# Synchronisation of the tensor engine with the weight loads in a hand-scheduled Sinkhorn, attention and mixture-of-experts kernel

A Trainium2 kernel in raw Bass, reviewed for correctness before it was run.

## The reference

~~~python
import numpy as np
import jax
import jax.numpy as jnp
def _softmax(x, axis=-1):
    return jax.nn.softmax(x, axis=axis)
def _gelu(x):
    return jax.nn.gelu(x, approximate=True)
def _silu(x):
    return jax.nn.silu(x)
def _sigmoid(x):
    return jax.nn.sigmoid(x)
def _layernorm(x, axis=-1, eps=1e-05):
    m = jnp.mean(x, axis=axis, keepdims=True)
    v = jnp.var(x, axis=axis, keepdims=True)
    return (x - m) / jnp.sqrt(v + eps)
def _scatter_add(tgt, idx, src, axis=0):
    return tgt.at[idx].add(src)
def _segment_sum(src, seg, n):
    return jax.ops.segment_sum(src, seg, n)
kernel_name = 'mk_adaln_attn_ffn_d1_seqx_r8_38aae3'
def setup_inputs(seed: int=0):
    np.random.seed(seed)
    _w = jnp.asarray
    def _rec_inputs():
        import jax
        import jax.numpy as jnp
        _rk = jax.random.key(seed)
        x = 0.5 + 0.2886 * jax.random.normal(jax.random.fold_in(_rk, 1), (8, 128, 128), jnp.float32)
        _lenS = 128 - jax.random.randint(jax.random.fold_in(_rk, 7), (8,), 0, max(1, 128 // 4) + 1, jnp.int32)
        _lenS2 = 128 - jax.random.randint(jax.random.fold_in(_rk, 8), (8,), 0, max(1, 128 // 4) + 1, jnp.int32)
        fside_BxS_0 = jax.random.uniform(jax.random.fold_in(_rk, 11), (8, 128), jnp.float32, 0.0, 0.999994)
        cond_1024 = jax.random.uniform(jax.random.fold_in(_rk, 12), (8, 128), jnp.float32, 0.0, 0.999943)
        return (x, fside_BxS_0, cond_1024)
    x, fside_BxS_0, cond_1024 = _rec_inputs()
    def _L0_cond_setup():
        import jax, jax.numpy as jnp
        import numpy as np
        MU = 0.1
        TOL = 1e-09
        ITERS = 30
        EPS = 1e-12
        def _sinkhorn(M, r, c):
            K = jnp.exp(-M / MU)
            K = K / jnp.maximum(K.sum(axis=(-2, -1), keepdims=True), EPS)
            r_ = r[..., None]
            c_ = c[..., None]
            u0 = r_
            u_prev0 = jnp.ones_like(u0)
            v0 = jnp.zeros_like(c_)
            def step(carry, _):
                u, u_prev, v = carry
                diff = jnp.sqrt(jnp.sum((u - u_prev) ** 2, axis=-1))
                active = jnp.max(diff) > TOL
                v_new = c_ / jnp.maximum(jnp.einsum('bnm,bnk->bmk', K, u), EPS)
                u_new = r_ / jnp.maximum(jnp.einsum('bnm,bmk->bnk', K, v_new), EPS)
                u2 = jnp.where(active, u_new, u)
                v2 = jnp.where(active, v_new, v)
                up2 = jnp.where(active, u, u_prev)
                return ((u2, up2, v2), None)
            (u, _, v), _ = jax.lax.scan(step, (u0, u_prev0, v0), None, length=ITERS + 1)
            P = u * K * jnp.swapaxes(v, -2, -1)
            return P
        key = jax.random.key(seed)
        k1, k2, k3 = jax.random.split(key, 3)
        B, N, Nc = (32, 128, 128)
        M = jax.random.uniform(k1, (B, N, Nc), dtype=jnp.float32)
        r = jax.random.uniform(k2, (B, N), dtype=jnp.float32)
        c = jax.random.uniform(k3, (B, Nc), dtype=jnp.float32)
        return {'M': M, 'r': r, 'c': c}
    _L0_cond_all = _L0_cond_setup()
    _L0_cond_in = {k: v for k, v in _L0_cond_all.items() if k in ()}
    del _L0_cond_all
    def _L0_attn_setup():
        import jax, jax.numpy as jnp
        import numpy as np
        HEAD_NUM = 16
        key = jax.random.key(seed)
        ks = jax.random.split(key, 9)
        B, S, D = (4, 256, 128)
        def xavier(k, shape):
            limit = jnp.sqrt(6.0 / (shape[0] + shape[1]))
            return jax.random.uniform(k, shape, jnp.float32, -limit, limit)
        return {'x': jax.random.normal(ks[0], (B, S, D), jnp.float32), 'Wq': xavier(ks[1], (D, D)), 'bq': jnp.zeros((D,), jnp.float32), 'Wk': xavier(ks[2], (D, D)), 'bk': jnp.zeros((D,), jnp.float32), 'Wv': xavier(ks[3], (D, D)), 'bv': jnp.zeros((D,), jnp.float32), 'Wo': xavier(ks[4], (D, D)), 'bo': jnp.zeros((D,), jnp.float32)}
    _L0_attn_all = _L0_attn_setup()
    _L0_attn_in = {k: v for k, v in _L0_attn_all.items() if k in ('Wq', 'bq', 'Wk', 'bk', 'Wv', 'bv', 'Wo', 'bo')}
    del _L0_attn_all
    def _L0_cond2_setup():
        import jax, jax.numpy as jnp
        import numpy as np
        import math
        IN_F = 128
        OUT_F = 128
        B = 16
        L = 512
        key = jax.random.key(seed)
        k1, k2, k3 = jax.random.split(key, 3)
        Efou = jax.random.normal(k1, (B, L, IN_F), dtype=jnp.float32)
        y = jax.random.normal(k2, (B, IN_F), dtype=jnp.float32)
        weight = jax.random.normal(k3, (1, OUT_F, IN_F, 1), dtype=jnp.float32)
        return {'Efou': Efou, 'y': y, 'weight': weight}
    _L0_cond2_all = _L0_cond2_setup()
    _L0_cond2_in = {k: v for k, v in _L0_cond2_all.items() if k in ('weight',)}
    del _L0_cond2_all
    def _L0_ffn_setup():
        import jax, jax.numpy as jnp
        import numpy as np
        H = 128
        I = 256
        E = 8
        B, S = (2, 512)
        EPS = 1e-05
        INIT = 0.02
        def _layernorm(x, w, b):
            mu = jnp.mean(x, axis=-1, keepdims=True)
            var = jnp.mean(jnp.square(x - mu), axis=-1, keepdims=True)
            return (x - mu) * jax.lax.rsqrt(var + EPS) * w + b
        key = jax.random.key(seed)
        ks = jax.random.split(key, 9)
        return {'hidden_states': jax.random.normal(ks[0], (B, S, H), jnp.float32), 'ln_w': jnp.ones((H,), jnp.float32), 'ln_b': jnp.zeros((H,), jnp.float32), 'router_w': jax.random.normal(ks[1], (H, E), jnp.float32) * INIT, 'gate_w': jax.random.normal(ks[2], (E, H, I), jnp.float32) * INIT, 'up_w': jax.random.normal(ks[3], (E, H, I), jnp.float32) * INIT, 'down_w': jax.random.normal(ks[4], (E, I, H), jnp.float32) * INIT, 'sh_gate': jax.random.normal(ks[5], (H, I), jnp.float32) * INIT, 'sh_up': jax.random.normal(ks[6], (H, I), jnp.float32) * INIT, 'sh_down': jax.random.normal(ks[7], (I, H), jnp.float32) * INIT}
    _L0_ffn_all = _L0_ffn_setup()
    _L0_ffn_in = {k: v for k, v in _L0_ffn_all.items() if k in ('ln_w', 'ln_b', 'router_w', 'gate_w', 'up_w', 'down_w', 'sh_gate', 'sh_up', 'sh_down')}
    del _L0_ffn_all
    return {'x': x, 'fside_BxS_0': fside_BxS_0, 'cond_1024': cond_1024, 'L0_attn_Wq': _L0_attn_in['Wq'], 'L0_attn_bq': _L0_attn_in['bq'], 'L0_attn_Wk': _L0_attn_in['Wk'], 'L0_attn_bk': _L0_attn_in['bk'], 'L0_attn_Wv': _L0_attn_in['Wv'], 'L0_attn_bv': _L0_attn_in['bv'], 'L0_attn_Wo': _L0_attn_in['Wo'], 'L0_attn_bo': _L0_attn_in['bo'], 'L0_cond2_weight': _L0_cond2_in['weight'], 'L0_ffn_ln_w': _L0_ffn_in['ln_w'], 'L0_ffn_ln_b': _L0_ffn_in['ln_b'], 'L0_ffn_router_w': _L0_ffn_in['router_w'], 'L0_ffn_gate_w': _L0_ffn_in['gate_w'], 'L0_ffn_up_w': _L0_ffn_in['up_w'], 'L0_ffn_down_w': _L0_ffn_in['down_w'], 'L0_ffn_sh_gate': _L0_ffn_in['sh_gate'], 'L0_ffn_sh_up': _L0_ffn_in['sh_up'], 'L0_ffn_sh_down': _L0_ffn_in['sh_down']}
def reference(x, fside_BxS_0, cond_1024, L0_attn_Wq, L0_attn_bq, L0_attn_Wk, L0_attn_bk, L0_attn_Wv, L0_attn_bv, L0_attn_Wo, L0_attn_bo, L0_cond2_weight, L0_ffn_ln_w, L0_ffn_ln_b, L0_ffn_router_w, L0_ffn_gate_w, L0_ffn_up_w, L0_ffn_down_w, L0_ffn_sh_gate, L0_ffn_sh_up, L0_ffn_sh_down):
    import jax
    import jax.numpy as jnp
    def _L0_cond_ref(M, r, c):
        import jax, jax.numpy as jnp
        import numpy as np
        MU = 0.1
        TOL = 1e-09
        ITERS = 30
        EPS = 1e-12
        def _sinkhorn(M, r, c):
            K = jnp.exp(-M / MU)
            K = K / jnp.maximum(K.sum(axis=(-2, -1), keepdims=True), EPS)
            r_ = r[..., None]
            c_ = c[..., None]
            u0 = r_
            u_prev0 = jnp.ones_like(u0)
            v0 = jnp.zeros_like(c_)
            def step(carry, _):
                u, u_prev, v = carry
                diff = jnp.sqrt(jnp.sum((u - u_prev) ** 2, axis=-1))
                active = jnp.max(diff) > TOL
                v_new = c_ / jnp.maximum(jnp.einsum('bnm,bnk->bmk', K, u), EPS)
                u_new = r_ / jnp.maximum(jnp.einsum('bnm,bmk->bnk', K, v_new), EPS)
                u2 = jnp.where(active, u_new, u)
                v2 = jnp.where(active, v_new, v)
                up2 = jnp.where(active, u, u_prev)
                return ((u2, up2, v2), None)
            (u, _, v), _ = jax.lax.scan(step, (u0, u_prev0, v0), None, length=ITERS + 1)
            P = u * K * jnp.swapaxes(v, -2, -1)
            return P
        return _sinkhorn(M, r, c)
    def _L0_attn_ref(x, Wq, bq, Wk, bk, Wv, bv, Wo, bo):
        import jax, jax.numpy as jnp
        import numpy as np
        HEAD_NUM = 16
        B, S, D = x.shape
        H = HEAD_NUM
        hd = D // H
        def proj(W, b):
            return (x @ W.T + b).reshape(B, S, H, hd).transpose(0, 2, 1, 3)
        Q, K, V = (proj(Wq, bq), proj(Wk, bk), proj(Wv, bv))
        scale = 1.0 / jnp.sqrt(jnp.float32(hd))
        scores = jnp.einsum('bhqd,bhkd->bhqk', Q, K) * scale
        attn = jax.nn.softmax(scores, axis=-1)
        out = jnp.einsum('bhqk,bhkd->bhqd', attn, V)
        out = out.transpose(0, 2, 1, 3).reshape(B, S, D)
        return out @ Wo.T + bo
    def _L0_cond2_ref(Efou, y, weight):
        import jax, jax.numpy as jnp
        import numpy as np
        import math
        IN_F = 128
        OUT_F = 128
        B = 16
        L = 512
        b, img_size, in_f = Efou.shape
        out_f = weight.shape[1]
        scale = 1.0 / math.sqrt(in_f)
        w = scale * weight[:, :, :, 0] * y[:, None, :]
        dnorm = jax.lax.rsqrt(jnp.sum(w * w, axis=2, keepdims=True) + 1e-08)
        w = w * dnorm
        E = Efou.reshape(b, in_f, img_size)
        x = jnp.einsum('boi,bil->bol', w, E)
        return x.reshape(b, img_size, out_f)
    def _L0_ffn_ref(hidden_states, ln_w, ln_b, router_w, gate_w, up_w, down_w, sh_gate, sh_up, sh_down):
        import jax, jax.numpy as jnp
        import numpy as np
        H = 128
        I = 256
        E = 8
        B, S = (2, 512)
        EPS = 1e-05
        INIT = 0.02
        def _layernorm(x, w, b):
            mu = jnp.mean(x, axis=-1, keepdims=True)
            var = jnp.mean(jnp.square(x - mu), axis=-1, keepdims=True)
            return (x - mu) * jax.lax.rsqrt(var + EPS) * w + b
        b, s, h = hidden_states.shape
        normed = _layernorm(hidden_states, ln_w, ln_b)
        xf = normed.reshape(-1, h)
        logits = xf @ router_w
        top_idx = jnp.argmax(logits, axis=-1)
        top_score = jax.nn.sigmoid(jnp.max(logits, axis=-1))
        def body(acc, ew):
            g, u, d, e = ew
            w = jnp.where(top_idx == e, top_score, 0.0)[:, None]
            xe = xf * w
            hmid = jax.nn.silu(xe @ g) * (xe @ u)
            return (acc + hmid @ d, None)
        routed, _ = jax.lax.scan(body, jnp.zeros_like(xf), (gate_w, up_w, down_w, jnp.arange(E)))
        shared = jax.nn.silu(xf @ sh_gate) * (xf @ sh_up) @ sh_down
        moe_out = (routed + shared).reshape(b, s, h)
        return hidden_states + moe_out
    x = x + _L0_attn_ref(_L0_cond_ref(x, fside_BxS_0, cond_1024), L0_attn_Wq, L0_attn_bq, L0_attn_Wk, L0_attn_bk, L0_attn_Wv, L0_attn_bv, L0_attn_Wo, L0_attn_bo)
    x = x + _L0_ffn_ref(_L0_cond2_ref(x, cond_1024, L0_cond2_weight), L0_ffn_ln_w, L0_ffn_ln_b, L0_ffn_router_w, L0_ffn_gate_w, L0_ffn_up_w, L0_ffn_down_w, L0_ffn_sh_gate, L0_ffn_sh_up, L0_ffn_sh_down)
    return x
_drawn_inputs = setup_inputs
def setup_inputs(seed=0):
    import zlib
    import numpy as np
    out = dict(_drawn_inputs(seed))
    spreads = {'L0_attn_bq': (0.0, 0.8),
     'L0_attn_bk': (0.0, 0.8),
     'L0_attn_bv': (0.0, 0.1),
     'L0_attn_bo': (0.0, 0.1),
     'L0_ffn_ln_w': (1.0, 0.6),
     'L0_ffn_ln_b': (0.0, 0.8)}
    factors = {'fside_BxS_0': 8.0,
     'L0_attn_Wq': 8.0,
     'L0_attn_Wk': 8.0,
     'L0_attn_Wv': 7.265,
     'L0_ffn_router_w': 8.0,
     'L0_ffn_gate_w': 8.0,
     'L0_ffn_up_w': 8.0,
     'L0_ffn_down_w': 8.0,
     'L0_ffn_sh_gate': 5.335,
     'L0_ffn_sh_up': 5.244,
     'L0_ffn_sh_down': 5.268}
    for name, (base, spread) in spreads.items():
        noise = np.random.default_rng([zlib.crc32(name.encode()), seed]).standard_normal(out[name].shape)
        drawn = base * np.exp(spread * noise) if base else spread * noise
        out[name] = jnp.asarray(drawn.astype(out[name].dtype))
    for name, factor in factors.items():
        out[name] = (out[name] * factor).astype(out[name].dtype)
    return out
~~~

## The kernel before

This version failed with a data race:

~~~text
RaceCondition: Single-core race (core 0)
READ(wqT_sb) without proper synchronization with prior op WRITE(wqT_sb) that updates w_in to 16, but this READ only waited on w_in >= 0. The prior op is SDMA packets on HWDGE queue of SP (qSPDynamicHW) engines 0,1,2,3,4,5,6,7,8,9,10,11,12,13,14,15 (#5 on engine 0).
Prior Instruction I-57 :  SP DMACopy out=[dt.float32@wqT_sb_set:[[128, 128], [1, 128]]] in=[dt.float32@wqT_dram_set:[[128, 128], [1, 128]]] queue=qSPDynamicHW mode=Copy oob_is_err=True cce_op=AluOpType.bypass single_packet=False ant_dge_precooked=True  update:S[w_in]+=16
Current Instruction I-570 :  PE Matmult wait:S[plan_ready]>=4 out=[dt.float32@bank0_set:[[512, 128], [1, 512]]] in=[dt.float32@planT_set:[[1024, 128], [1, 512]], dt.float32@wqT_sb_set:[[128, 128], [1, 128]]] start_tensor_calc=True stop_tensor_calc=True tile_size=(128, 128) tile_position=(0, 0)  update:S[proj_mm]++1
~~~

~~~python
from contextlib import ExitStack
import numpy as np
import concourse.bass as bass
from concourse import mybir
F32 = mybir.dt.float32
BF16 = mybir.dt.bfloat16
I32 = mybir.dt.int32
ALU = mybir.AluOpType
ACT = mybir.ActivationFunctionType
AX = mybir.AxisListType
P = 128
B = 8
H = 16
HD = P // H
HG = 4
G = H // HG
HB = B // 2
E = 8
FF = 256
FC = FF // P
NT = 512
STEPS = 31
MU = 0.1
TOL = 1e-9
EPS = 1e-12
LN_EPS = 1e-5
DN_EPS = 1e-8
def adaln_attn_ffn(nc, x, xT, r, c, wqT, wkT, wvT, woT, bias_cols, bo, modT, router, gate_up, down, out):
    with ExitStack() as ctx:
        def sb(name, shape, dt=F32):
            return ctx.enter_context(nc.sbuf_tensor(name, shape, dt))
        def sem(name):
            return ctx.enter_context(nc.semaphore(name))
        x_sb = sb("x_sb", [P, B, P])
        xT_sb = sb("xT_sb", [P, B, P])
        r_sb = sb("r_sb", [P, B])
        c_sb = sb("c_sb", [P, B])
        wqT_sb = sb("wqT_sb", [P, P])
        wkT_sb = sb("wkT_sb", [P, P])
        wvT_sb = sb("wvT_sb", [P, P])
        woT_sb = sb("woT_sb", [P, P])
        cols = sb("cols", [P, 5])
        bo_row = sb("bo_row", [P, P])
        modT_sb = sb("modT_sb", [P, P])
        router_sb = sb("router_sb", [P, E])
        gu_sb = sb("gu_sb", [P, E + 1, 2 * FF])
        down_sb = sb("down_sb", [P, E + 1, FC, P])
        ident = sb("ident", [P, P])
        ones = sb("ones", [P, P])
        head_of = sb("head_of", [P, H])
        quad = sb("quad", [P, HG])
        bias_q = sb("bias_q", [P, HG + 1])
        bias_k = sb("bias_k", [P, HG])
        pick = sb("pick", [B * E, B * E, P], BF16)
        order = sb("order", [P, E])
        kr = sb("kr", [P, B, P])
        kcT = sb("kcT", [P, B, P])
        rowsum = sb("rowsum", [P, B])
        total = sb("total", [P, B])
        inv_total = sb("inv_total", [P, B])
        rs = sb("rs", [P, B])
        cs = sb("cs", [P, B])
        inv = sb("inv", [P, 2, B])
        kept = sb("kept", [P, 2, B])
        clamped = sb("clamped", [P, 2, B])
        u_now = sb("u_now", [P, B])
        u_prev = sb("u_prev", [P, B])
        u_diff = sb("u_diff", [P, B])
        moved = sb("moved", [P, B])
        moved_any = sb("moved_any", [P, 1])
        active = sb("active", [P, 1])
        diag = sb("diag", [P, B, P])
        vcol = sb("vcol", [P, B])
        planT = sb("planT", [P, B, P])
        qT = sb("qT", [P, B, P])
        kT_head = sb("kT_head", [P, HG, B, P])
        v9 = sb("v9", [P, B, H, HD + 1])
        neg_max = sb("neg_max", [P, 2, HG])
        shifted = sb("shifted", [P, 2, HG, P])
        probs = sb("probs", [P, 2, HG, P])
        probsT = sb("probsT", [P, 2, HG, P])
        inv_den = sb("inv_den", [P, H])
        o_sb = sb("o_sb", [P, P])
        oT_sb = sb("oT_sb", [P, P])
        x2 = sb("x2", [P, B, P])
        wmodT = sb("wmodT", [P, B, P])
        mod_sq = sb("mod_sq", [P, P])
        c_sq = sb("c_sq", [P, B])
        dnorm = sb("dnorm", [P, B])
        h_sb = sb("h_sb", [P, B, P])
        stats = sb("stats", [P, B, 6])
        mv = sb("mv", [P, B, 2])
        rstd = sb("rstd", [P, B])
        xn = sb("xn", [P, B, P])
        xfT = sb("xfT", [P, B, P])
        best = sb("best", [P, B])
        hit = sb("hit", [P, B, E])
        hit2 = sb("hit2", [P, B, E])
        first = sb("first", [P, B])
        score = sb("score", [P, B])
        gate = sb("gate", [P, B, E])
        gateT = sb("gateT", [B * E, P], F32)
        gateT3 = sb("gateT3", [B * E, 3, P], BF16)
        gate_rest = sb("gate_rest", [B * E, 2, P])
        xeT = sb("xeT", [P, 2, NT])
        silu = sb("silu", [P, 2, NT])
        hmid = sb("hmid", [P, 2, NT])
        moeT = sb("moeT", [P, B, P])
        y_sb = sb("y_sb", [P, B, P])
        bank = [ctx.enter_context(nc.psum_tensor(f"bank{i}", [P, 512], F32)) for i in range(8)]
        xt_in = sem("xt_in")
        x_in = sem("x_in")
        small_in = sem("small_in")
        w_in = sem("w_in")
        ffn_in = sem("ffn_in")
        const_made = sem("const_made")
        const2_made = sem("const2_made")
        exp_done = sem("exp_done")
        total_mm = sem("total_mm")
        dve_step = sem("dve_step")
        kernels_made = sem("kernels_made")
        w_mm = [sem(f"w_mm{i}") for i in range(2)]
        z_mm = [sem(f"z_mm{i}") for i in range(2)]
        clamp_done = sem("clamp_done")
        iw_ready = [sem(f"iw_ready{i}") for i in range(2)]
        iz_ready = [sem(f"iz_ready{i}") for i in range(2)]
        u_taken = sem("u_taken")
        pool_step = sem("pool_step")
        moved_ready = sem("moved_ready")
        moved_mm = sem("moved_mm")
        any_done = sem("any_done")
        active_done = sem("active_done")
        diag_ready = sem("diag_ready")
        plan_mm = sem("plan_mm")
        plan_ready = sem("plan_ready")
        proj_mm = sem("proj_mm")
        qk_act = sem("qk_act")
        k_dve = sem("k_dve")
        v_ready = sem("v_ready")
        bias_made = sem("bias_made")
        mod_ready = sem("mod_ready")
        norm_in = sem("norm_in")
        norm_sqrt = sem("norm_sqrt")
        kept_done = sem("kept_done")
        commit_open = sem("commit_open")
        flags_open = sem("flags_open")
        s_mm = sem("s_mm")
        max_done = sem("max_done")
        shift_done = sem("shift_done")
        prob_done = sem("prob_done")
        pt_mm = sem("pt_mm")
        pt_ready = sem("pt_ready")
        o_mm = sem("o_mm")
        tail_mm = sem("tail_mm")
        tail_sb = sem("tail_sb")
        act_tail = sem("act_tail")
        dn_mm = sem("dn_mm")
        ln_mm = sem("ln_mm")
        ln_sb = sem("ln_sb")
        logit_mm = sem("logit_mm")
        score_exp = sem("score_exp")
        gate_ready = sem("gate_ready")
        gateT_mm = sem("gateT_mm")
        gate3_ready = sem("gate3_ready")
        mask_mm = sem("mask_mm")
        xe_ready = sem("xe_ready")
        gu_mm = sem("gu_mm")
        silu_done = sem("silu_done")
        hmid_ready = sem("hmid_ready")
        down_mm = sem("down_mm")
        moe_sb = sem("moe_sb")
        moe_mm = sem("moe_mm")
        y_ready = sem("y_ready")
        out_done = sem("out_done")
        block = ctx.enter_context(nc.Block())
        N_SMALL = 4
        N_W = 6
        def evac(act, t):
            act.wait_ge(pt_mm, t + 1)
            if t >= 2:
                act.wait_ge(o_mm, t - 1)
            nc.scalar.activation(probsT[:, t % 2], bank[2 + t % 2][:], ACT.Copy).then_inc(pt_ready, 1)
        def down_product(pe, mm, k):
            e, half, ch = k // (2 * FC), k // FC % 2, k % FC
            pe.wait_ge(hmid_ready, k + 1)
            mm(bank[6 + half][:], down_sb[:, e, ch, :], hmid[:, k % 2, :], start=(e == 0 and ch == 0),
               stop=(e == E and ch == FC - 1)).then_inc(down_mm, 1)
        @block.sync
        def _(sp):
            sp.dma_start(x_sb[:], x.rearrange("b n m -> n b m")).then_inc(x_in, 16)
            for t, s in ((r_sb, r), (c_sb, c), (cols, bias_cols), (modT_sb, modT)):
                sp.dma_start(t[:], s).then_inc(small_in, 16)
            for t, s in ((wqT_sb, wqT), (wkT_sb, wkT), (wvT_sb, wvT), (woT_sb, woT), (router_sb, router)):
                sp.dma_start(t[:], s).then_inc(w_in, 16)
            sp.dma_start(bo_row[:], bo.partition_broadcast(P)).then_inc(w_in, 16)
            sp.dma_start(gu_sb[:], gate_up).then_inc(ffn_in, 16)
            sp.dma_start(down_sb[:], down).then_inc(ffn_in, 16)
            for b in range(B):
                sp.wait_ge(y_ready, b + 1)
                sp.dma_start(out[b], y_sb[:, b, :]).then_inc(out_done, 16)
            sp.wait_ge(out_done, 16 * B)
        @block.gpsimd
        def _(pool):
            g = nc.gpsimd
            g.memset(ident[:], 0.0).then_inc(pool_step, 1)
            g.memset(head_of[:], 1.0).then_inc(pool_step, 1)
            g.memset(pick[:], 0.0).then_inc(pool_step, 1)
            g.memset(u_prev[:], 1.0).then_inc(pool_step, 1)
            g.memset(ones[:], 1.0).then_inc(const_made, 1)
            pool.wait_ge(pool_step, 4)
            g.affine_select(out=ident[:], in_=ident[:], compare_op=ALU.not_equal, fill=1.0, base=0,
                            pattern=[[-1, P]], channel_multiplier=1).then_inc(const_made, 1)
            g.affine_select(out=head_of[:], in_=head_of[:], compare_op=ALU.is_ge, fill=0.0, base=0,
                            pattern=[[-HD, H]], channel_multiplier=1).then_inc(pool_step, 1)
            pool.wait_ge(pool_step, 5)
            g.affine_select(out=head_of[:], in_=head_of[:], compare_op=ALU.is_ge, fill=0.0, base=HD - 1,
                            pattern=[[HD, H]], channel_multiplier=-1).then_inc(const2_made, 1)
            g.affine_select(out=pick[:], in_=pick[:], compare_op=ALU.not_equal, fill=1.0, base=0,
                            pattern=[[-1, B * E], [0, P]], channel_multiplier=1).then_inc(const2_made, 1)
            g.memset(v9[:], 1.0).then_inc(const2_made, 1)
            g.iota(order[:], pattern=[[-1, E]], base=E, channel_multiplier=0,
                   allow_small_or_imprecise_dtypes=True).then_inc(const2_made, 1)
            base = 6
            pool.wait_ge(small_in, 16 * N_SMALL)
            g.tensor_scalar(mod_sq[:], modT_sb[:], float(P) ** -0.5, None, ALU.mult).then_inc(pool_step, 1)
            g.tensor_tensor(c_sq[:], c_sb[:], c_sb[:], ALU.mult).then_inc(mod_ready, 1)
            pool.wait_ge(pool_step, base)
            g.tensor_tensor(mod_sq[:], mod_sq[:], mod_sq[:], ALU.mult).then_inc(mod_ready, 1)
            pool.wait_ge(small_in, 16 * N_SMALL)
            with g.Fori(0, STEPS) as i:
                for half in range(2):
                    pool.wait_ge(iz_ready[half], i + 1)
                g.tensor_tensor(u_now[:], r_sb[:], inv[:, 1, :], ALU.mult).then_inc(u_taken, 1)
                pool.wait_ge(u_taken, i + 1)
                g.tensor_tensor(u_diff[:], u_now[:], u_prev[:], ALU.subtract).then_inc(pool_step, 1)
                pool.wait_ge(pool_step, i * 3 + (base + 1))
                g.tensor_tensor(u_diff[:], u_diff[:], u_diff[:], ALU.mult).then_inc(pool_step, 1)
                g.tensor_copy(u_prev[:], u_now[:]).then_inc(pool_step, 1)
                pool.wait_ge(pool_step, i * 3 + (base + 3))
                pool.wait_ge(moved_mm, i)
                pool.sem_inc(flags_open, 1)
                g.tensor_scalar(moved[:], u_diff[:], TOL * TOL, None, ALU.is_gt).then_inc(moved_ready, 1)
            pool.wait_ge(w_in, 16 * N_W)
            for b in range(B):
                g.tensor_tensor(x_sb[:, b, :], x_sb[:, b, :], bo_row[:], ALU.add).then_inc(mod_ready, 1)
                g.tensor_scalar(wmodT[:, b, :], modT_sb[:], c_sb[:, b:b + 1], float(P) ** -0.5, ALU.mult,
                                ALU.mult).then_inc(mod_ready, 1)
        @block.scalar
        def _(act):
            act.dma_start(xT_sb[:], xT.rearrange("b m n -> m b n")).then_inc(xt_in, 16)
            for b in range(B):
                act.wait_ge(x_in, 16)
                nc.scalar.activation(kr[:, b, :], x_sb[:, b, :], ACT.Exp, scale=-1.0 / MU,
                                     accum_out=rowsum[:, b:b + 1]).then_inc(exp_done, 1)
            for b in range(B):
                act.wait_ge(xt_in, 16)
                nc.scalar.activation(kcT[:, b, :], xT_sb[:, b, :], ACT.Exp, scale=-1.0 / MU).then_inc(exp_done, 1)
            act.wait_ge(norm_in, 1)
            nc.scalar.activation(dnorm[:], dnorm[:], ACT.Sqrt).then_inc(norm_sqrt, 1)
            act.wait_ge(bias_made, 2)
            for half in range(2):
                bs = slice(HB * half, HB * half + HB)
                act.wait_ge(proj_mm, 2 * half + 1)
                nc.scalar.activation(qT[:, bs, :], bank[2 * half][:], ACT.Identity, bias=bias_q[:, HG:HG + 1],
                                     scale=float(HD) ** -0.5).then_inc(qk_act, 1)
                act.wait_ge(proj_mm, 2 * half + 2)
                for hh in range(2):
                    nc.scalar.activation(kT_head[:, hh, bs, :], bank[2 * half + 1][:], ACT.Identity,
                                         bias=bias_k[:, hh:hh + 1], scale=quad[:, hh:hh + 1]).then_inc(qk_act, 1)
            def tail(b):
                act.wait_ge(tail_mm, 3 * b + 1)
                nc.scalar.activation(oT_sb[:], bank[5][:, 0:P], ACT.Identity, bias=cols[:, 2:3]).then_inc(act_tail, 1)
            for t in range(B * G):
                act.wait_ge(shift_done, t + 1)
                if t >= 2:
                    act.wait_ge(pt_mm, t - 1)
                nc.scalar.activation(probs[:, t % 2], shifted[:, t % 2], ACT.Exp).then_inc(prob_done, 1)
                if t >= 1:
                    evac(act, t - 1)
                if t >= 6 and (t - 6) % G == 0:
                    tail((t - 6) // G)
            evac(act, B * G - 1)
            tail(B - 1)
            act.wait_ge(ln_sb, 1)
            nc.scalar.activation(rstd[:], mv[:, :, 1], ACT.Sqrt).then_inc(act_tail, 1)
            act.wait_ge(ln_sb, 2 + 2 * B + 1)
            nc.scalar.activation(score[:], best[:], ACT.Exp, scale=-1.0).then_inc(score_exp, 1)
            k = 0
            for e in range(E + 1):
                for half in range(2):
                    for ch in range(FC):
                        act.wait_ge(gu_mm, 2 * k + 1)
                        if k >= 2:
                            act.wait_ge(hmid_ready, k - 1)
                        nc.scalar.activation(silu[:, k % 2, :], bank[2 + k % 2][:], ACT.Silu).then_inc(silu_done, 1)
                        k += 1
        @block.tensor
        def _(pe):
            mm = nc.tensor.matmul
            pe.wait_ge(const_made, 2)
            pe.wait_ge(exp_done, B)
            mm(bank[0][:, 0:B], ones[:], rowsum[:], start=True, stop=True).then_inc(total_mm, 1)
            pe.wait_ge(mod_ready, 2)
            mm(bank[5][:, 0:B], mod_sq[:], c_sq[:], start=True, stop=True).then_inc(dn_mm, 1)
            pe.wait_ge(kernels_made, 2 * B)
            with pe.Fori(0, STEPS) as i:
                for half in range(2):
                    pe.wait_ge(iz_ready[half], i + 1)
                    for b in range(HB * half, HB * half + HB):
                        last = mm(bank[half][:, b:b + 1], kr[:, b, :], inv[:, 1, b:b + 1], start=True, stop=True)
                    last.then_inc(w_mm[half], 1)
                pe.wait_ge(moved_ready, i + 1)
                pe.wait_ge(any_done, i)
                mm(bank[4][:, 0:B], ones[:], moved[:], start=True, stop=True).then_inc(moved_mm, 1)
                for half in range(2):
                    pe.wait_ge(iw_ready[half], i + 1)
                    for b in range(HB * half, HB * half + HB):
                        last = mm(bank[2 + half][:, b:b + 1], kcT[:, b, :], inv[:, 0, b:b + 1], start=True, stop=True)
                    last.then_inc(z_mm[half], 1)
            for b in range(B):
                pe.wait_ge(diag_ready, b + 1)
                mm(bank[5 + b // HB][:, P * (b % HB):P * (b % HB) + P], kr[:, b, :], diag[:, b, :],
                   start=True, stop=True).then_inc(plan_mm, 1)
            for half in range(2):
                bs = slice(HB * half, HB * half + HB)
                pe.wait_ge(plan_ready, HB * half + HB)
                mm(bank[2 * half][:], wqT_sb[:], planT[:, bs, :], start=True, stop=True).then_inc(proj_mm, 1)
                mm(bank[2 * half + 1][:], wkT_sb[:], planT[:, bs, :], start=True, stop=True).then_inc(proj_mm, 1)
            for half in range(2):
                for b in range(HB * half, HB * half + HB):
                    last = mm(bank[7 if half else 4][:, P * (b % HB):P * (b % HB) + P], planT[:, b, :], wvT_sb[:],
                              start=True, stop=True)
                last.then_inc(proj_mm, 1)
            pe.wait_ge(qk_act, 6)
            pe.wait_ge(k_dve, 4)
            def scores(t):
                b, q = divmod(t, G)
                rows = slice(32 * q, 32 * q + 32)
                if t >= 2:
                    pe.wait_ge(shift_done, t - 1)
                mm(bank[t % 2][:], qT[rows, b, :], kT_head[rows, :, b, :], start=True, stop=True).then_inc(s_mm, 1)
            def transposes(t):
                pe.wait_ge(prob_done, t + 1)
                if t >= 2:
                    pe.wait_ge(pt_ready, t - 1)
                for hh in range(HG):
                    last = nc.tensor.transpose(bank[2 + t % 2][:, P * hh:P * hh + P], probs[:, t % 2, hh, :], ident[:])
                last.then_inc(pt_mm, 1)
            def weighted(t):
                b, q = divmod(t, G)
                pe.wait_ge(pt_ready, t + 1)
                if t == 0:
                    pe.wait_ge(v_ready, 2)
                if q == 0 and b >= 2:
                    pe.wait_ge(tail_sb, 4 * (b - 2) + 1)
                for hh in range(HG):
                    h = HG * q + hh
                    last = mm(bank[4 + 3 * (b % 2)][:, (HD + 1) * h:(HD + 1) * (h + 1)], probsT[:, t % 2, hh, :], v9[:, b, h, :],
                              start=True, stop=True)
                last.then_inc(o_mm, 1)
            def tail(b, part):
                if part == 0:
                    pe.wait_ge(tail_sb, 4 * b + 1)
                    nc.tensor.transpose(bank[5][:, 0:P], o_sb[:], ident[:]).then_inc(tail_mm, 1)
                if part == 1:
                    pe.wait_ge(act_tail, b + 1)
                    mm(bank[6][:, 0:P], oT_sb[:], woT_sb[:], start=True, stop=True).then_inc(tail_mm, 1)
                if part == 2:
                    pe.wait_ge(tail_sb, 4 * b + 2)
                    if b == 0:
                        pe.wait_ge(mod_ready, 2 + 2 * B)
                    mm(bank[5][:, 0:P], wmodT[:, b, :], x2[:, b, :], start=True, stop=True).then_inc(tail_mm, 1)
            scores(0)
            scores(1)
            for t in range(B * G):
                transposes(t)
                if t >= 1:
                    weighted(t - 1)
                if t + 2 < B * G:
                    scores(t + 2)
                if t >= 5 and (t - 5) % G < 3:
                    tail((t - 5) // G, (t - 5) % G)
            weighted(B * G - 1)
            for part in range(3):
                tail(B - 1, part)
            for b in range(B):
                pe.wait_ge(ln_sb, 2 + b + 1)
                if b >= 2:
                    pe.wait_ge(ln_sb, 2 + B + b - 1)
                nc.tensor.transpose(bank[b % 2][:, 0:P], xn[:, b, :], ident[:]).then_inc(ln_mm, 1)
            for b in range(B):
                pe.wait_ge(ln_sb, 2 + B + b + 1)
                last = mm(bank[4][:, E * b:E * b + E], xfT[:, b, :], router_sb[:], start=True, stop=True)
            last.then_inc(logit_mm, 1)
            pe.wait_ge(gate_ready, 1)
            nc.tensor.transpose(bank[4][0:B * E, 0:P], gate[:].rearrange("p b e -> p (b e)"), ident[:]).then_inc(gateT_mm, 1)
            pe.wait_ge(gate3_ready, 3)
            def mask(k):
                e, half = divmod(k, 2)
                if k >= 2:
                    pe.wait_ge(xe_ready, k - 1)
                for b in range(HB * half, HB * half + HB):
                    o = P * (b % HB)
                    for part in range(3):
                        last = mm(bank[k % 2][:, o:o + P], pick[:, E * b + e, :], gateT3[:, part, :],
                                  start=(part == 0), stop=(part == 2))
                last.then_inc(mask_mm, 1)
            mask(0)
            k = 0
            for e in range(E + 1):
                for half in range(2):
                    n = 2 * e + half
                    if n + 1 < 2 * E:
                        mask(n + 1)
                    if e < E:
                        pe.wait_ge(xe_ready, n + 1)
                        src = xeT[:, n % 2, :]
                    else:
                        src = xfT[:, HB * half:HB * half + HB, :]
                    for ch in range(FC):
                        if k >= 2:
                            pe.wait_ge(silu_done, k - 1)
                            pe.wait_ge(hmid_ready, k - 1)
                        mm(bank[2 + k % 2][:], gu_sb[:, e, P * ch:P * ch + P], src, start=True, stop=True).then_inc(gu_mm, 1)
                        mm(bank[4 + k % 2][:], gu_sb[:, e, FF + P * ch:FF + P * ch + P], src,
                           start=True, stop=True).then_inc(gu_mm, 1)
                        if k >= 1:
                            down_product(pe, mm, k - 1)
                        k += 1
            down_product(pe, mm, k - 1)
            for b in range(B):
                pe.wait_ge(moe_sb, b // HB + 1)
                if b >= 2:
                    pe.wait_ge(y_ready, b - 1)
                nc.tensor.transpose(bank[b % 2][:, 0:P], moeT[:, b, :], ident[:]).then_inc(moe_mm, 1)
        @block.vector
        def _(dve):
            v = nc.vector
            count = [0]
            def done(ins):
                count[0] += 1
                ins.then_inc(dve_step, 1)
                dve.wait_ge(dve_step, count[0])
            dve.wait_ge(small_in, 16 * N_SMALL)
            v.memset(kept[:, 0, :], 0.0)
            v.memset(kept[:, 1, :], 1.0)
            v.memset(active[:], 1.0)
            done(v.memset(inv[:], 1.0))
            dve.wait_ge(total_mm, 1)
            done(v.tensor_scalar(total[:], bank[0][:, 0:B], EPS, None, ALU.max))
            done(v.reciprocal(inv_total[:], total[:]))
            v.tensor_tensor(rs[:], r_sb[:], inv_total[:], ALU.mult)
            done(v.tensor_tensor(cs[:], c_sb[:], inv_total[:], ALU.mult))
            for b in range(B):
                v.tensor_scalar(kr[:, b, :], kr[:, b, :], rs[:, b:b + 1], None, ALU.mult).then_inc(kernels_made, 1)
            for b in range(B):
                dve.wait_ge(exp_done, B + b + 1)
                v.tensor_scalar(kcT[:, b, :], kcT[:, b, :], cs[:, b:b + 1], None, ALU.mult).then_inc(kernels_made, 1)
            dve.wait_ge(dn_mm, 1)
            v.tensor_scalar(dnorm[:], bank[5][:, 0:B], DN_EPS, None, ALU.add).then_inc(norm_in, 1)
            for half in range(2):
                v.memset(inv[:, 1, HB * half:HB * half + HB], 1.0).then_inc(iz_ready[half], 1)
            with dve.Fori(0, STEPS) as i:
                for half in range(2):
                    bs = slice(HB * half, HB * half + HB)
                    dve.wait_ge(w_mm[half], i + 1)
                    v.tensor_scalar(clamped[:, 0, bs], bank[half][:, bs], EPS, None, ALU.max).then_inc(clamp_done, 1)
                    dve.wait_ge(clamp_done, i * 4 + (half + 1))
                    v.reciprocal(inv[:, 0, bs], clamped[:, 0, bs]).then_inc(iw_ready[half], 1)
                dve.wait_ge(moved_mm, i + 1)
                v.tensor_reduce(moved_any[:], bank[4][:, 0:B], AX.X, ALU.max).then_inc(any_done, 1)
                dve.wait_ge(any_done, i + 1)
                v.tensor_scalar(active[:], moved_any[:], 0.5, active[:], ALU.is_gt, ALU.mult).then_inc(active_done, 1)
                dve.wait_ge(u_taken, i + 1)
                for half in range(2):
                    bs = slice(HB * half, HB * half + HB)
                    dve.wait_ge(z_mm[half], i + 1)
                    v.tensor_scalar(clamped[:, 1, bs], bank[2 + half][:, bs], EPS, None, ALU.max).then_inc(clamp_done, 1)
                    dve.wait_ge(clamp_done, i * 4 + (half + 3))
                    v.reciprocal(inv[:, 1, bs], clamped[:, 1, bs]).then_inc(iz_ready[half], 1)
                dve.wait_ge(active_done, i + 1)
                dve.wait_ge(iz_ready[0], i + 2)
                dve.wait_ge(iz_ready[1], i + 2)
                dve.sem_inc(commit_open, 1)
                v.copy_predicated(kept[:].rearrange("p k b -> p (k b)"),
                                  active[:].bitcast(I32).broadcast_to([P, 2 * B]),
                                  inv[:].rearrange("p k b -> p (k b)")).then_inc(kept_done, 1)
            dve.wait_ge(kept_done, STEPS)
            done(v.tensor_tensor(vcol[:], c_sb[:], kept[:, 0, :], ALU.mult))
            for b in range(B):
                v.tensor_scalar(diag[:, b, :], ident[:], kept[:, 1, b:b + 1], None, ALU.mult).then_inc(diag_ready, 1)
            for b in range(B):
                dve.wait_ge(plan_mm, HB * (b // HB + 1))
                v.tensor_scalar(planT[:, b, :], bank[5 + b // HB][:, P * (b % HB):P * (b % HB) + P],
                                vcol[:, b:b + 1], None, ALU.mult).then_inc(plan_ready, 1)
            dve.wait_ge(w_in, 16 * N_W)
            dve.wait_ge(const2_made, 4)
            done(v.tensor_reduce(quad[:], head_of[:].rearrange("p (q h) -> p h q", q=G), AX.X, ALU.add))
            v.tensor_scalar(bias_q[:, HG:HG + 1], cols[:, 0:1], float(HD) ** -0.5, None, ALU.mult).then_inc(bias_made, 1)
            v.tensor_scalar(bias_k[:], quad[:], cols[:, 1:2], None, ALU.mult).then_inc(bias_made, 1)
            dve.wait_ge(bias_made, 2)
            dve.wait_ge(norm_sqrt, 1)
            v.reciprocal(dnorm[:], dnorm[:]).then_inc(bias_made, 1)
            for half in range(2):
                bs = slice(HB * half, HB * half + HB)
                dve.wait_ge(qk_act, 3 * half + 3)
                for hh in range(2, HG):
                    v.tensor_scalar(kT_head[:, hh, bs, :], bank[2 * half + 1][:], quad[:, hh:hh + 1],
                                    bias_k[:, hh:hh + 1], ALU.mult, ALU.add).then_inc(k_dve, 1)
            for half in range(2):
                bs = slice(HB * half, HB * half + HB)
                dve.wait_ge(proj_mm, 5 + half)
                v.tensor_copy(v9[:, bs, :, 0:HD], bank[7 if half else 4][:].rearrange("p (b h d) -> p b h d", b=HB, h=H)
                              ).then_inc(v_ready, 1)
            def softmax_front(t):
                dve.wait_ge(s_mm, t + 1)
                v.tensor_reduce(neg_max[:, t % 2], bank[t % 2][:].rearrange("p (h k) -> p h k", h=HG), AX.X, ALU.max,
                                negate=True).then_inc(max_done, 1)
                dve.wait_ge(max_done, t + 1)
                if t >= 2:
                    dve.wait_ge(prob_done, t - 1)
                v.tensor_tensor(shifted[:, t % 2], bank[t % 2][:].rearrange("p (h k) -> p h k", h=HG),
                                neg_max[:, t % 2].unsqueeze(2).broadcast_to([P, HG, P]), ALU.add).then_inc(shift_done, 1)
            def tail(b, part):
                if part == 0:
                    dve.wait_ge(o_mm, G * (b + 1))
                    o = bank[4 + 3 * (b % 2)][:, 0:H * (HD + 1)].rearrange("p (h d) -> p h d", h=H)
                    done(v.reciprocal(inv_den[:], o[:, :, HD]))
                    if b:
                        dve.wait_ge(tail_mm, 3 * (b - 1) + 1)
                    v.tensor_tensor(o_sb[:].rearrange("p (h d) -> p h d", h=H), o[:, :, 0:HD],
                                    inv_den[:].unsqueeze(2).broadcast_to([P, H, HD]), ALU.mult).then_inc(tail_sb, 1)
                if part == 1:
                    dve.wait_ge(tail_mm, 3 * b + 2)
                    if b == 0:
                        dve.wait_ge(mod_ready, 2 + 2 * B)
                    v.tensor_tensor(x2[:, b, :], bank[6][:, 0:P], x_sb[:, b, :], ALU.add).then_inc(tail_sb, 1)
                if part == 2:
                    dve.wait_ge(tail_mm, 3 * b + 3)
                    v.tensor_scalar(h_sb[:, b, :], bank[5][:, 0:P], dnorm[:, b:b + 1], None, ALU.mult).then_inc(tail_sb, 1)
                    dve.wait_ge(tail_sb, 4 * b + 3)
                    v.bn_stats(stats[:, b, :], h_sb[:, b, :]).then_inc(tail_sb, 1)
            for t in range(B * G):
                softmax_front(t)
                if t >= 5 and (t - 5) % G < 3:
                    tail((t - 5) // G, (t - 5) % G)
            for part in range(3):
                tail(B - 1, part)
            dve.wait_ge(tail_sb, 4 * B)
            for b in range(B):
                last = v.bn_aggr(mv[:, b, :], stats[:, b, :])
            done(last)
            v.tensor_scalar(mv[:, :, 1], mv[:, :, 1], LN_EPS, None, ALU.add).then_inc(ln_sb, 1)
            dve.wait_ge(act_tail, B + 1)
            v.reciprocal(rstd[:], rstd[:]).then_inc(ln_sb, 1)
            dve.wait_ge(ln_sb, 2)
            for b in range(B):
                v.tensor_scalar(xn[:, b, :], h_sb[:, b, :], mv[:, b, 0:1], rstd[:, b:b + 1], ALU.subtract,
                                ALU.mult).then_inc(ln_sb, 1)
            for b in range(B):
                dve.wait_ge(ln_mm, b + 1)
                v.tensor_scalar(xfT[:, b, :], bank[b % 2][:, 0:P], cols[:, 3:4], cols[:, 4:5], ALU.mult,
                                ALU.add).then_inc(ln_sb, 1)
            logits = bank[4][:, 0:B * E].rearrange("p (b e) -> p b e", b=B)
            dve.wait_ge(logit_mm, 1)
            v.tensor_reduce(best[:], logits, AX.X, ALU.max).then_inc(ln_sb, 1)
            dve.wait_ge(ln_sb, 2 + 2 * B + 1)
            done(v.tensor_tensor(hit[:], logits, best[:].unsqueeze(2).broadcast_to([P, B, E]), ALU.is_equal))
            done(v.tensor_tensor(hit2[:], hit[:], order[:].unsqueeze(1).broadcast_to([P, B, E]), ALU.mult))
            done(v.tensor_reduce(first[:], hit2[:], AX.X, ALU.max))
            done(v.tensor_tensor(hit[:], hit2[:], first[:].unsqueeze(2).broadcast_to([P, B, E]), ALU.is_equal))
            dve.wait_ge(score_exp, 1)
            done(v.tensor_scalar(score[:], score[:], 1.0, None, ALU.add))
            done(v.reciprocal(score[:], score[:]))
            v.tensor_tensor(gate[:], hit[:], score[:].unsqueeze(2).broadcast_to([P, B, E]), ALU.mult).then_inc(gate_ready, 1)
            dve.wait_ge(gateT_mm, 1)
            v.tensor_copy(gateT3[:, 0, :], bank[4][0:B * E, 0:P]).then_inc(gate3_ready, 1)
            done(v.tensor_copy(gateT[:], bank[4][0:B * E, 0:P]))
            dve.wait_ge(gate3_ready, 1)
            done(v.tensor_tensor(gate_rest[:, 0, :], gateT[:], gateT3[:, 0, :], ALU.subtract))
            v.tensor_copy(gateT3[:, 1, :], gate_rest[:, 0, :]).then_inc(gate3_ready, 1)
            dve.wait_ge(gate3_ready, 2)
            done(v.tensor_tensor(gate_rest[:, 1, :], gate_rest[:, 0, :], gateT3[:, 1, :], ALU.subtract))
            v.tensor_copy(gateT3[:, 2, :], gate_rest[:, 1, :]).then_inc(gate3_ready, 1)
            def masked(n):
                half = n % 2
                dve.wait_ge(mask_mm, n + 1)
                if n >= 2:
                    dve.wait_ge(gu_mm, 4 * (n - 1))
                v.tensor_tensor(xeT[:, n % 2, :], bank[n % 2][:],
                                xfT[:, HB * half:HB * half + HB, :].rearrange("p b t -> p (b t)"),
                                ALU.mult).then_inc(xe_ready, 1)
            masked(0)
            k = 0
            for n in range(2 * (E + 1)):
                if n + 1 < 2 * E:
                    masked(n + 1)
                for ch in range(FC):
                    dve.wait_ge(silu_done, k + 1)
                    dve.wait_ge(gu_mm, 2 * k + 2)
                    if k >= 2:
                        dve.wait_ge(down_mm, k - 1)
                    v.tensor_tensor(hmid[:, k % 2, :], bank[4 + k % 2][:], silu[:, k % 2, :], ALU.mult).then_inc(hmid_ready, 1)
                    k += 1
            for half in range(2):
                dve.wait_ge(down_mm, k - (FC if half == 0 else 0))
                v.tensor_copy(moeT[:, HB * half:HB * half + HB, :],
                              bank[6 + half][:].rearrange("p (b t) -> p b t", b=HB)).then_inc(moe_sb, 1)
            for b in range(B):
                done(v.tensor_tensor(y_sb[:, b, :], x2[:, b, :], h_sb[:, b, :], ALU.add))
                dve.wait_ge(moe_mm, b + 1)
                v.tensor_tensor(y_sb[:, b, :], bank[b % 2][:, 0:P], y_sb[:, b, :], ALU.add).then_inc(y_ready, 1)
def kernel(**inputs):
    import concourse.bacc as bacc
    from concourse.bass_utils import run_bass_kernel_spmd
    a = {k: np.asarray(t) for k, t in inputs.items()}
    gate_up = np.concatenate([np.concatenate([a["L0_ffn_gate_w"], a["L0_ffn_up_w"]], axis=2),
                              np.concatenate([a["L0_ffn_sh_gate"], a["L0_ffn_sh_up"]], axis=1)[None]])
    down = np.concatenate([a["L0_ffn_down_w"], a["L0_ffn_sh_down"][None]])
    laid = {
        "x": a["x"],
        "xT": a["x"].transpose(0, 2, 1),
        "r": a["fside_BxS_0"].T,
        "c": a["cond_1024"].T,
        "wqT": a["L0_attn_Wq"].T,
        "wkT": a["L0_attn_Wk"].T,
        "wvT": a["L0_attn_Wv"].T,
        "woT": a["L0_attn_Wo"].T,
        "bias_cols": np.stack([a["L0_attn_bq"], a["L0_attn_bk"], a["L0_attn_bv"], a["L0_ffn_ln_w"],
                               a["L0_ffn_ln_b"]], axis=1),
        "bo": a["L0_attn_bo"],
        "modT": a["L0_cond2_weight"][0, :, :, 0].T,
        "router": a["L0_ffn_router_w"],
        "gate_up": gate_up.transpose(1, 0, 2),
        "down": down.reshape(E + 1, FC, P, P).transpose(2, 0, 1, 3),
    }
    laid = {f"{k}_dram": np.ascontiguousarray(t) for k, t in laid.items()}
    nc = bacc.Bacc("TRN2", target_bir_lowering=False, num_devices=1)
    args = [nc.dram_tensor(k, t.shape, mybir.dt.from_np(t.dtype), kind="ExternalInput").ap() for k, t in laid.items()]
    args.append(nc.dram_tensor("out_dram", (B, P, P), F32, kind="ExternalOutput").ap())
    adaln_attn_ffn(nc, *args)
    got = run_bass_kernel_spmd(nc, [laid], core_ids=[0])
    return got.results[0]["out_dram"]
~~~

## The change

The kernel runs a 31-step Sinkhorn plan, 16-head attention on that plan, a modulated product with a layer norm, and a top-1 mixture of eight experts plus a shared expert. Everything is on one core, with explicit semaphores between five engines. All weights are loaded once by the sync engine's queue at the start and stay in SBUF. This version makes the tensor engine wait for the attention and router weights to land before the first projection, so that its matmuls are ordered after those loads.

~~~diff
--- before.py
+++ after.py
@@ -320,8 +320,9 @@
             for b in range(B):
                 pe.wait_ge(diag_ready, b + 1)
                 mm(bank[5 + b // HB][:, P * (b % HB):P * (b % HB) + P], kr[:, b, :], diag[:, b, :],
                    start=True, stop=True).then_inc(plan_mm, 1)
+            pe.wait_ge(w_in, 16 * N_W)
             for half in range(2):
                 bs = slice(HB * half, HB * half + HB)
                 pe.wait_ge(plan_ready, HB * half + HB)
                 mm(bank[2 * half][:], wqT_sb[:], planT[:, bs, :], start=True, stop=True).then_inc(proj_mm, 1)
~~~

## The check

The check is the build for the chip, then a run in the instruction-level simulator with its race detector on. The run must end, and the outputs must be finite and agree with the reference within bounds. The ways it can end:

A. it passes
B. a data race: two accesses to the same memory (SBUF, PSUM or DRAM) that nothing orders, a PSUM bank conflict among them
C. a semaphore race: a wait that different increments can meet, or an increment or clear that is not ordered with a wait and can change what the wait sees
D. deadlock or hang: instructions wait on each other for ever, whether the build finds the cycle, the simulator stops, or the run times out
E. NaN or inf turns up in an output or on the way
F. wrong values: finite, but they differ from the reference by more than the check allows
G. a read of memory that was never written or still holds another tile's data, or an access out of bounds
H. the build refuses the kernel: no space, an operand or instruction that the hardware rules do not allow, or a check of the builder such as low-precision accumulation
I. the chip stops the program with an error

## The review, before the run

**The added wait.** `w_in` is raised by five loads in the loop and by `bo_row`, so 6 × 16 = 96. `pe.wait_ge(w_in, 16 * N_W)` asks for 96, the full count. No partial value can satisfy it, and nothing the loads need depends on PE, so it cannot hang. It stands before the first read of `wqT_sb` and therefore covers `wkT_sb`, `wvT_sb`, `woT_sb` and `router_sb`, all read later by PE. The reported race is closed.

**Other loads, by semaphore.**
- `x_in`: ACT waits for it. Pool's later write to `x_sb` is ordered through `exp_done`, `total_mm` and `iz_ready`.
- `xt_in`: ACT waits for it.
- `small_in`: DVE and Pool wait for 64. ACT's use of `cols` follows `bias_made`.
- `ffn_in`: raised by `sp.dma_start(gu_sb[:], gate_up).then_inc(ffn_in, 16)` and by the `down_sb` load, 32 in all. No engine contains a wait on it.

**The doubtful place.** PE reads `gu_sb[:, e, P * ch:P * ch + P]` in the expert loop, and `down_product` reads `down_sb[:, e, ch, :]`. Before the first of these PE has waited for `gate3_ready` 3, `xe_ready` 1 and, much earlier, `w_in` 96. None of those chains passes through an engine that waited on `ffn_in`.

The two loads sit behind the `w_in` loads on the same queue, so `w_in` says nothing about them. Even a later transfer's completion would not prove an earlier one done where the later one runs on fewer SDMA engines, as the Trainium skill's page "DMA: Bandwidth & Descriptors" explains. In simulated time the loads have surely landed by then. That was equally true of `wqT_sb` after 31 Sinkhorn steps, and the detector still refused it because the read had waited on `w_in >= 0`. The first gate matmul has the same form: a write raising `ffn_in` to 16, and a read that waited for 0.

**Does anything fail earlier?**
- Projections: `proj_mm` runs 1 to 6. ACT waits 2·half+1 and 2·half+2, DVE waits 5+half. DVE reads the K bank only after `qk_act` 3·half+3, so the two never share it.
- Scores: banks 0/1 are reused after `shift_done` t−1, `shifted` after `prob_done` t−1, `probs` after `pt_mm` t−1, `probsT` after `o_mm` t−1. All match a depth of two.
- Output banks 4/7: `weighted` at b ≥ 2 waits for `tail_sb` 4(b−2)+1, the read of that bank. `v_ready` 2 covers the V evacuation.
- Tails: `tail_sb` rises 4 per batch, `tail_mm` 3, `act_tail` 1. For batch b the three parts run at t = 4b+5, +6, +7; PE, ACT and DVE orders form no cycle. Batch 7 runs after the loop.
- `mod_ready` reaches 2 + 16 = 18, the value awaited.
- Layer norm: `ln_sb` is 1, 2, 3–10, 11–18, 19. PE's reuse wait 2+B+b−1 is the evacuation of b−2. `act_tail` 9 is the square root.
- Same-engine DVE reads such as `dnorm` follow later waits on DVE's own increments.
- Gate: `gateT3` has three increments and PE waits for 3. Bank 4 is free by then.
- Layouts: `planT`, the quadrant masks, the reshape to [o, l] rows, and first-index argmax by `order` agree with the reference.
- Initialisation: `v9` is set to 1.0 before its partial overwrite, and each PSUM bank is written before it is read. No NaN source was found.
- Build: the previous version reached simulation with the same operands, so one more wait should not trouble the builder.

**Least trust:** the first gate/up matmul on `gu_sb`, and next the `down_sb` product. A wait for `ffn_in` 32 before the expert loop would close both.

Chances: A 3%, B 92%, C 1%, D 1%, E 0.5%, F 1%, G 1%, H 0.3%, I 0.2%.

Forecast: B.

## The result

The version failed with a data race.

~~~text
RaceCondition: Single-core race (core 0)
READ(gu_sb) without proper synchronization with prior op WRITE(gu_sb) that updates ffn_in to 16, but this READ only waited on ffn_in >= 0. The prior op is SDMA packets on HWDGE queue of SP (qSPDynamicHW) engines 0,1,2,3,4,5,6,7,8,9,10,11,12,13,14,15 (#11 on engine 0).
Prior Instruction I-63 :  SP DMACopy out=[dt.float32@gu_sb_set:[[4608, 128], [1, 4608]]] in=[dt.float32@gate_up_dram_set:[[4608, 128], [1, 4608]]] queue=qSPDynamicHW mode=Copy oob_is_err=True cce_op=AluOpType.bypass single_packet=False ant_dge_precooked=True  update:S[ffn_in]+=16
Current Instruction I-1120 :  PE Matmult wait:S[xe_ready]>=1 out=[dt.float32@bank2_set:[[512, 128], [1, 512]]] in=[dt.float32@xeT_set:[[1024, 128], [1, 512]], dt.float32@gu_sb_set:[[4608, 128], [1, 128]]] start_tensor_calc=True stop_tensor_calc=True tile_size=(128, 128) tile_position=(0, 0)  update:S[gu_mm]++1
~~~

## The repair

A later version passed the same check. Against the failing version:

~~~diff
--- before.py
+++ after.py
@@ -407,6 +407,7 @@
                                   start=(part == 0), stop=(part == 2))
                 last.then_inc(mask_mm, 1)
             mask(0)
+            pe.wait_ge(ffn_in, 32)
             k = 0
             for e in range(E + 1):
                 for half in range(2):
~~~

## Why

**The fault.** SP loads the expert weights with `sp.dma_start(gu_sb[:], gate_up).then_inc(ffn_in, 16)` and `sp.dma_start(down_sb[:], down).then_inc(ffn_in, 16)`. These raise `ffn_in` to 32 in all. In the failing version no engine waits on `ffn_in`, so the increments order nothing.

**How the message arises.** The refused read is PE instruction I-1120. Its wait is `xe_ready>=1`, its output is `bank2` and its operand is a 128-column slice of `gu_sb`. In the expert loop the wait is `pe.wait_ge(xe_ready, n + 1)` and the gate output is `bank[2 + k % 2][:]`. `xe_ready>=1` means n = 0, so e = 0 and half = 0. `bank2` means k is even, so ch = 0. This is the first gate matmul of the loop, the first instruction in PE order that touches `gu_sb`.

Before it PE has waited for `gate3_ready` 3, `xe_ready` 1 and `w_in` 96, among others. Those increments come from DVE and from other loads, and no engine behind them waited on `ffn_in` either. The detector therefore credits the read with `ffn_in >= 0`, while the `gu_sb` write raises it to 16.

**What the change did.** `pe.wait_ge(w_in, 16 * N_W)` removed the earlier report. The previous run stopped at I-570 on `wqT_sb`; this one went on to I-1120. The six loads on `w_in` add up to 96, which is `16 * N_W`. The two FFN loads count on another semaphore and are issued after those six, so a wait on `w_in` cannot cover them. The reported fault was cured, and a second one of the same kind, already in the version before, became the first to be reported.

**The repair.** The one line `pe.wait_ge(ffn_in, 32)` is the whole difference to the version that passed. Two loads of 16 give 32, so the value is reached only when both are complete. A wait for 16 would be weaker, because partial increments of the two loads could add up to it (not run).

The line stands before the loop. It therefore precedes, in PE's own program, every read of `gu_sb` and every `down_product` call, which reads `down_sb`. It stands after `mask(0)`, which reads only `pick` and `gateT3` and needs no FFN weights.

It cannot hang: SP issues both loads before its first wait, `sp.wait_ge(y_ready, b + 1)`. It is a cure and not a silencer, because the reads are now really ordered after the completion of the data they use.

**What the evidence does not settle.** The run stopped at the first race, so no report on `down_sb` was ever printed. That its first read was unordered in the same way follows from the code; a refusal of that read was not run. Nor does any output show whether the simulated data had already landed when the matmul read it.

## On a chip

The order is missing on a chip too, since nothing in the code makes PE wait for these loads, and a late load would feed stale bytes to the expert matmuls without an error. The Trainium skill's page "DMA: Bandwidth & Descriptors" says only the full semaphore count shows that a transfer has landed. In practice the loads are issued at the start and first read after 31 Sinkhorn steps and the attention, so harm looks unlikely; this rests on the code and that page, and no chip run is shown.

## The review in hindsight

The review was right in letter, buffer and instruction. The deciding step was listing the loads by semaphore instead of stopping at the one that had been reported: "No engine contains a wait on it." It then checked that no indirect chain passed through `ffn_in`, and used the earlier message's `w_in >= 0` to conclude that elapsed time would not satisfy the detector. The wait it proposed, `ffn_in` 32 before the expert loop, is the line that the passing version added.

The pass of that version, one line away, also bears out the review's other findings that nothing else would fail this check. One remark went beyond the evidence: "In simulated time the loads have surely landed by then" is an estimate that no output shows, though the forecast did not rest on it.

## What to carry to other kernels

When a missing wait on a load is repaired, list every load with its semaphore and find, for each engine that reads the data, a wait it makes itself or inherits through a chain. The race detector stops at the first fault, so one report says nothing about later loads. A semaphore that is raised and never waited on orders nothing, however long before the read the load was issued. Where several transfers in flight share a semaphore, a value below the sum of their increments does not show which of them has landed.
